# Start-up order on GpSimd and the first TensorE waits of the attention score pipeline

A Trainium2 kernel in raw Bass, reviewed for correctness before it was run.

## The reference

~~~python
import numpy as np
import jax
import jax.numpy as jnp
def _softmax(x, axis=-1):
    return jax.nn.softmax(x, axis=axis)
def _gelu(x):
    return jax.nn.gelu(x, approximate=True)
def _silu(x):
    return jax.nn.silu(x)
def _sigmoid(x):
    return jax.nn.sigmoid(x)
def _layernorm(x, axis=-1, eps=1e-05):
    m = jnp.mean(x, axis=axis, keepdims=True)
    v = jnp.var(x, axis=axis, keepdims=True)
    return (x - m) / jnp.sqrt(v + eps)
def _scatter_add(tgt, idx, src, axis=0):
    return tgt.at[idx].add(src)
def _segment_sum(src, seg, n):
    return jax.ops.segment_sum(src, seg, n)
kernel_name = 'mk_flamingo_gated_d1_seqx_r8_193534'
def setup_inputs(seed: int=0):
    np.random.seed(seed)
    _w = jnp.asarray
    def _rec_inputs():
        import jax
        import jax.numpy as jnp
        _rk = jax.random.key(seed)
        x = 7.22e-05 + 1 * jax.random.normal(jax.random.fold_in(_rk, 1), (16, 64, 256), jnp.float32)
        _lenS = 64 - jax.random.randint(jax.random.fold_in(_rk, 7), (16,), 0, max(1, 64 // 4) + 1, jnp.int32)
        _lenS2 = 64 - jax.random.randint(jax.random.fold_in(_rk, 8), (16,), 0, max(1, 64 // 4) + 1, jnp.int32)
        _ctx_2048P = jax.random.normal(jax.random.fold_in(_rk, 11), (16, 16, 256), jnp.float32)
        _ctx_2048c = jax.random.dirichlet(jax.random.fold_in(_rk, 511), 0.3 * jnp.ones((16,), jnp.float32), (16, 64))
        _ctx_2048t = jnp.einsum('bsk,bkd->bsd', _ctx_2048c, _ctx_2048P)
        _ctx_2048t = _ctx_2048t * jax.lax.rsqrt(jnp.mean(jnp.square(_ctx_2048t)) + 1e-12) * 0.953939
        ctx_2048 = 4.13588e-05 + 0.999923 * (_ctx_2048t + 0.3 * jax.random.normal(jax.random.fold_in(_rk, 611), (16, 64, 256), jnp.float32))
        _g = jax.random.normal(jax.random.fold_in(_rk, 9001), (2, 1), jnp.float32)
        _g = jnp.sign(_g) * jnp.maximum(jnp.abs(_g), 1.0) + (_g == 0) * 1.0
        g_xattn = _g[0]
        g_ffn = _g[1]
        return (x, ctx_2048, g_xattn, g_ffn)
    x, ctx_2048, g_xattn, g_ffn = _rec_inputs()
    def _L0_xattn_setup():
        import jax, jax.numpy as jnp
        import numpy as np
        N_HEAD = 8
        key = jax.random.key(seed)
        k1, k2, k3 = jax.random.split(key, 3)
        B, D, L = (4, 128, 256)
        q = jax.random.normal(k1, (B, D, L), dtype=jnp.float32)
        k = jax.random.normal(k2, (B, D, L), dtype=jnp.float32)
        v = jax.random.normal(k3, (B, D, L), dtype=jnp.float32)
        gamma = jnp.ones((), dtype=jnp.float32)
        return {'q': q, 'k': k, 'v': v, 'gamma': gamma}
    _L0_xattn_all = _L0_xattn_setup()
    _L0_xattn_in = {k: v for k, v in _L0_xattn_all.items() if k in ('gamma',)}
    del _L0_xattn_all
    def _L0_ffn_setup():
        import jax, jax.numpy as jnp
        import numpy as np
        EPS = 1e-05
        RMS_EPS = 1e-06
        def activation_quant(x, num_bits=8):
            qn = -2 ** (num_bits - 1)
            qp = 2 ** (num_bits - 1) - 1
            xf = x.astype(jnp.float32)
            s = qp / jnp.clip(jnp.max(jnp.abs(xf), axis=-1, keepdims=True), EPS, None)
            return (jnp.clip(jnp.round(xf * s), qn, qp) / s).astype(x.dtype)
        def weight_quant(w):
            wf = w.astype(jnp.float32)
            s = 1.0 / jnp.clip(jnp.mean(jnp.abs(wf)), EPS, None)
            return (jnp.clip(jnp.round(wf * s), -1.0, 1.0) / s).astype(w.dtype)
        def bit_linear(x, w):
            qx = x + jax.lax.stop_gradient(activation_quant(x) - x)
            qw = w + jax.lax.stop_gradient(weight_quant(w) - w)
            return jnp.einsum('bsh,oh->bso', qx, qw)
        def rms_norm(x, weight, eps=RMS_EPS):
            xf = x.astype(jnp.float32)
            var = jnp.mean(xf * xf, axis=-1, keepdims=True)
            return weight * (xf * jax.lax.rsqrt(var + eps)).astype(x.dtype)
        key = jax.random.key(seed)
        k1, k2, k3, k4 = jax.random.split(key, 4)
        B, S, H, I = (2, 256, 256, 1024)
        scale = 1.0 / np.sqrt(H)
        return {'x': jax.random.normal(k1, (B, S, H), dtype=jnp.float32), 'w_gate': jax.random.normal(k2, (I, H), dtype=jnp.float32) * scale, 'w_up': jax.random.normal(k3, (I, H), dtype=jnp.float32) * scale, 'w_down': jax.random.normal(k4, (H, I), dtype=jnp.float32) * (1.0 / np.sqrt(I)), 'ln_weight': jnp.ones((I,), dtype=jnp.float32)}
    _L0_ffn_all = _L0_ffn_setup()
    _L0_ffn_in = {k: v for k, v in _L0_ffn_all.items() if k in ('w_gate', 'w_up', 'w_down', 'ln_weight')}
    del _L0_ffn_all
    return {'x': x, 'ctx_2048': ctx_2048, 'g_xattn': g_xattn, 'g_ffn': g_ffn, 'L0_xattn_gamma': _L0_xattn_in['gamma'], 'L0_ffn_w_gate': _L0_ffn_in['w_gate'], 'L0_ffn_w_up': _L0_ffn_in['w_up'], 'L0_ffn_w_down': _L0_ffn_in['w_down'], 'L0_ffn_ln_weight': _L0_ffn_in['ln_weight']}
def reference(x, ctx_2048, g_xattn, g_ffn, L0_xattn_gamma, L0_ffn_w_gate, L0_ffn_w_up, L0_ffn_w_down, L0_ffn_ln_weight):
    import jax
    import jax.numpy as jnp
    def _L0_xattn_ref(q, k, v, gamma):
        import jax, jax.numpy as jnp
        import numpy as np
        N_HEAD = 8
        B, Dq, Lq = q.shape
        Dv, Lk = (v.shape[-2], v.shape[-1])
        h = N_HEAD
        dq = Dq // h
        dv = Dv // h
        qh = q.reshape(B, h, dq, Lq)
        kh = k.reshape(B, h, dq, Lk)
        vh = v.reshape(B, h, dv, Lk)
        scale = 1.0 / jnp.sqrt(jnp.asarray(dq, dtype=q.dtype))
        qk = jnp.einsum('bhdq,bhdl->bhql', qh, kh) * scale
        sm = jax.nn.softmax(qk, axis=-1)
        ret = jnp.einsum('bhql,bhdl->bhdq', sm, vh)
        ret = ret.reshape(B, Dv, Lq)
        return gamma * ret
    def _L0_ffn_ref(x, w_gate, w_up, w_down, ln_weight):
        import jax, jax.numpy as jnp
        import numpy as np
        EPS = 1e-05
        RMS_EPS = 1e-06
        def activation_quant(x, num_bits=8):
            qn = -2 ** (num_bits - 1)
            qp = 2 ** (num_bits - 1) - 1
            xf = x.astype(jnp.float32)
            s = qp / jnp.clip(jnp.max(jnp.abs(xf), axis=-1, keepdims=True), EPS, None)
            return (jnp.clip(jnp.round(xf * s), qn, qp) / s).astype(x.dtype)
        def weight_quant(w):
            wf = w.astype(jnp.float32)
            s = 1.0 / jnp.clip(jnp.mean(jnp.abs(wf)), EPS, None)
            return (jnp.clip(jnp.round(wf * s), -1.0, 1.0) / s).astype(w.dtype)
        def bit_linear(x, w):
            qx = x + jax.lax.stop_gradient(activation_quant(x) - x)
            qw = w + jax.lax.stop_gradient(weight_quant(w) - w)
            return jnp.einsum('bsh,oh->bso', qx, qw)
        def rms_norm(x, weight, eps=RMS_EPS):
            xf = x.astype(jnp.float32)
            var = jnp.mean(xf * xf, axis=-1, keepdims=True)
            return weight * (xf * jax.lax.rsqrt(var + eps)).astype(x.dtype)
        h = jax.nn.silu(bit_linear(x, w_gate)) * bit_linear(x, w_up)
        h = rms_norm(h, ln_weight)
        return bit_linear(h, w_down)
    x = x + jnp.tanh(g_xattn[0]) * _L0_xattn_ref(_layernorm(x, axis=-1), ctx_2048, ctx_2048, L0_xattn_gamma)
    x = x + jnp.tanh(g_ffn[0]) * _L0_ffn_ref(_layernorm(x, axis=-1), L0_ffn_w_gate, L0_ffn_w_up, L0_ffn_w_down, L0_ffn_ln_weight)
    return x
_drawn_inputs = setup_inputs
def setup_inputs(seed=0):
    import zlib
    import numpy as np
    out = dict(_drawn_inputs(seed))
    spreads = {'L0_ffn_ln_weight': (1.0, 0.2)}
    factors = {}
    for name, (base, spread) in spreads.items():
        noise = np.random.default_rng([zlib.crc32(name.encode()), seed]).standard_normal(out[name].shape)
        drawn = base * np.exp(spread * noise) if base else spread * noise
        out[name] = jnp.asarray(drawn.astype(out[name].dtype))
    for name, factor in factors.items():
        out[name] = (out[name] * factor).astype(out[name].dtype)
    return out
~~~

## The kernel before

This version passed the check below.

Parts that the change does not touch are left out, as marked.

~~~python
import concourse.bass as bass
from concourse import mybir
from contextlib import ExitStack
F32 = mybir.dt.float32
BF16 = mybir.dt.bfloat16
ALU = mybir.AluOpType
ACT = mybir.ActivationFunctionType
AX = mybir.AxisListType
P = 128
UNITS, ROWS, COLS = 16, 64, 256
HEADS, DH = 8, 8
INNER = 1024
TILES = UNITS * ROWS // P
KC = COLS // P
IC = INNER // P
BUFS = 4
LN_EPS, CLIP_EPS, RMS_EPS = 1e-5, 1e-5, 1e-6
QMAX = 127.0
ROUND = 1.5 * 2.0 ** 23
SHIFT_ROW = 96
TWO_ONES = 1.0 + 0x3F80 / 2.0 ** 23
LEAD = 5
ITERS = UNITS // BUFS
DMA = 16
FREE = 2
# ... lines 26 to 28 left out
def build(nc, xh_d, kh_d, vt_d, xtok_d, gx_d, gf_d, gamma_d, wg_d, wu_d, wd_d, lnw_d, scr_q, scr_k, scr_o, scr_i, out_d):
    ctx = ExitStack()
    with ctx:
        def sb(name, shape, dt):
            return ctx.enter_context(nc.sbuf_tensor(name, shape, dt))
        def ps(name, shape, dt):
            return ctx.enter_context(nc.psum_tensor(name, shape, dt))
        def sem(name):
            return ctx.enter_context(nc.semaphore(name))
        FREE_N = HEADS * COLS
        HALF = FREE_N // 2
# ... lines 40 to 45 left out
        qs = sb("qs", [P, BUFS, FREE_N], BF16)
        ks = sb("ks", [P, BUFS, FREE_N], BF16)
        zrow = sb("zrow", [2, FREE_N], BF16)
        vt = sb("vt", [P, KC, UNITS * ROWS], F32)
        vw = sb("vw", [P, 2, KC, HEADS, 32], F32)
# ... lines 51 to 117 left out
        pool_step = sem("pool_step"); q_clear = sem("q_clear"); k_clear = sem("k_clear")
        zero_set = sem("zero_set"); consts = sem("consts")
        stat = sem("stat"); mean_var = sem("mean_var"); var_eps = sem("var_eps"); rstd = sem("rstd")
        normed = sem("normed"); rq_done = sem("rq_done"); rk_done = sem("rk_done")
# ... lines 122 to 145 left out
        b_rstd = sem("b_rstd"); y_scale = sem("y_scale"); y_scaled = sem("y_scaled"); y_int = sem("y_int")
        h_turned = sem("h_turned"); h_copied = sem("h_copied"); down_done = sem("down_done")
        o_ready = sem("o_ready"); o_out = [sem("o_out0"), sem("o_out1")]
        passed = [sem(f"passed{n}") for n in range(4)]
        block = ctx.enter_context(nc.Block())
        STACK0 = [2 * DMA] * BUFS
        SHIFT = 2 * DMA
        STACK = 3 * DMA
        @block.sync
        def _(sp):
            for par in range(2):
                sp.sem_inc(o_out[par], DMA)
            for h in range(2):
                half = slice(h * HALF, (h + 1) * HALF)
                sp.dma_start(qf[:, half], xh_d[:, half]).then_inc(xh_in[h], DMA)
                sp.dma_start(kf[:, half], kh_d[:, half]).then_inc(kh_in[h], DMA)
            for n, g in enumerate((gx_d, gf_d, gamma_d)):
                sp.dma_start(gates[:, n:n + 1], g.rearrange("(a n) -> a n", a=1).to_broadcast((P, 1))).then_inc(gate_in, DMA)
            def part_to_dram(scr, at, src, n, h):
                half = slice(h * HALF, (h + 1) * HALF)
                sp.dma_start(scr[:, at, :, half], src[:, n, half]).then_inc(parts_out[h], DMA)
            def parts_to_dram(which, h):
                for key, n, done in which:
                    sp.wait_ge(done, h + 1)
                    if key:
                        part_to_dram(scr_k, n, kp, n, h)
                        if n < 2:
                            part_to_dram(scr_k, n + 3, kp, n, h)
                    else:
                        part_to_dram(scr_q, n, qp, n, h)
            parts = [(True, 0, k1_cast), (True, 1, k2_cast), (True, 2, k3_done),
                     (False, 0, q1_cast), (False, 1, q2_cast), (False, 2, q3_done)]
            def load_stack(unit, k, lo, n_cols, arrived):
                src = scr_q[bass.ds(unit, 1), :, :, lo:lo + n_cols].rearrange("o n d c -> (o n d) c")
                sp.dma_start(qs[0:9 * DH, k, lo:lo + n_cols],
                             bass.AP(src.tensor, src.offset, [[0, 3], [FREE_N, 3 * DH], [1, n_cols]])).then_inc(arrived, DMA)
                src = scr_k[bass.ds(unit, 1), :, :, lo:lo + n_cols].rearrange("o n d c -> (o n d) c")
                sp.dma_start(ks[0:9 * DH, k, lo:lo + n_cols],
                             bass.AP(src.tensor, src.offset, [[DH * FREE_N, 3], [FREE_N, 3 * DH], [1, n_cols]])).then_inc(arrived, DMA)
            parts_to_dram(parts, 0)
            parts_to_dram(parts[:1], 1)
            sp.wait_ge(q_clear, 1)
            sp.wait_ge(k_clear, 1)
            sp.wait_ge(parts_out[0], 8 * DMA)
            load_stack(0, 0, 0, HALF, first_in)
            parts_to_dram(parts[1:], 1)
            sp.wait_ge(parts_out[1], 8 * DMA)
            load_stack(0, 0, HALF, HALF, stack_in[0])
            for unit in range(1, BUFS):
                load_stack(unit, unit, 0, FREE_N, stack_in[unit])
            sp.dma_start(vt[:, :, :], vt_d.rearrange("(c p) n -> p c n", p=P)).then_inc(vt_in, DMA)
            def next_stack(i, k):
                sp.wait_ge(scored, i * 16 + 4 * (k + 1))
                sp.sem_inc(passed[3], 1)
                sp.dma_start(qs[SHIFT_ROW:SHIFT_ROW + 2, k, :], zrow[:, :]).then_inc(stack_in[k], DMA)
                load_stack(i * BUFS + (k + BUFS), k, 0, FREE_N, stack_in[k])
            def shift_rows(i, k):
                buf = k % BUFS
                sp.wait_ge(max_cut, i * BUFS + (k + 1))
                for n in range(2):
                    row = qs[SHIFT_ROW + n:SHIFT_ROW + n + 1, buf, :].rearrange("o (h q) -> o h q", q=P)
                    sp.dma_start(row, mp[:, n, :]).then_inc(shift_in[buf], DMA)
            def load_weight(n, w_d, chunks):
                sp.dma_start(wf[:, n, :].rearrange("p (c n) -> p c n", c=chunks),
                             w_d.rearrange("(c p) n -> p c n", p=P)).then_inc(w_in[n], DMA)
            shift_rows(0, 0)
            load_weight(0, wg_d, KC)
            load_weight(1, wu_d, KC)
            shift_rows(0, 1)
            load_weight(2, wd_d, IC)
            def inv_to_dram(i, m):
                sp.wait_ge(den_gated, i * 2 + (m + 1))
                sp.sem_inc(passed[3], 1)
                sp.dma_start(scr_i[bass.ds(i * 2 + m, 1)].rearrange("o p n -> (o p) n"),
                             inv[:, bass.ds(i * 2 + m, 1), :].rearrange("p o n -> p (o n)")).then_inc(inv_out[m % 2], DMA)
            def inv_by_token(i, m):
                par = m % 2
                sp.wait_ge(att_done, i * 2 + (m - 1 + FREE))
                sp.sem_inc(passed[3], 1)
                sp.wait_ge(inv_out[par], i * DMA + (m // 2 + 1) * DMA)
                sp.sem_inc(passed[3], 1)
                src = scr_i[bass.ds(i * 2 + m, 1)].rearrange("o p n -> (o p) n")
                src = bass.AP(src.tensor, src.offset, [[COLS, 2 * HEADS], [0, DH], [1, COLS]])
                sp.dma_start(invt[:, par, :], src).then_inc(inv_in[par], DMA)
            def turn(i, k, first, last):
                if not last:
                    next_stack(i, k)
                if k == 3 and not first:
                    inv_to_dram(i, -1)
                if not last or k + 2 < BUFS:
                    shift_rows(i, k + 2)
                if k == 0 and not first:
                    inv_to_dram(i, -2)
                if k == 1 and not first:
                    inv_by_token(i, -2)
                if k == 3 and not first:
                    inv_by_token(i, -1)
            for k in range(BUFS):
                turn(0, k, True, False)
                if k == 1:
                    sp.dma_start(x1[:, :, :], xtok_d.rearrange("(t p) n -> p t n", p=P)).then_inc(xtok_in, DMA)
                    sp.dma_start(lnw[:, :], lnw_d.rearrange("(a n) -> a n", a=1).to_broadcast((P, INNER))).then_inc(lnw_in, DMA)
            with sp.Fori(1, ITERS - 1) as i:
                for k in range(BUFS):
                    turn(i, k, False, False)
            for k in range(BUFS):
                turn(ITERS - 1, k, False, True)
            for m in range(2):
                inv_to_dram(ITERS - 1, m)
                inv_by_token(ITERS - 1, m)
            out_v = out_d.rearrange("(t p) n -> t p n", p=P)
            with sp.Fori(0, TILES // 2) as i:
                for par in range(2):
                    sp.wait_ge(o_ready, i * 2 + (par + 1 + FREE1))
                    sp.sem_inc(passed[3], 1)
                    sp.dma_start(out_v[bass.ds(i * 2 + par, 1)].rearrange("o p n -> (o p) n"), ot[:, par, :]).then_inc(o_out[par], DMA)
            for par in range(2):
                sp.wait_ge(o_out[par], (TILES // 2 + 1) * DMA)
        @block.gpsimd
        def _(pool):
            pool.sem_inc(att_done, FREE)
            steps = [0]
            def step(ins):
                steps[0] += 1
                ins.then_inc(pool_step, 1)
                pool.wait_ge(pool_step, steps[0])
            step(nc.gpsimd.memset(mhalf[:, :], -0.5))
            nc.gpsimd.memset(ks[64:P, :, :].bitcast(F32), 0.0).then_inc(k_clear, 1)
            pool.wait_ge(k_clear, 1)
            for h in range(2):
                pool.wait_ge(var_eps, h + 1)
                nc.gpsimd.tensor_tensor(rs[:, 4 * h:4 * h + 4], ve[:, 4 * h:4 * h + 4], mhalf[:, 0:4], ALU.pow).then_inc(rstd, 1)
                half = slice(h * HALF, (h + 1) * HALF)
                pool.wait_ge(rk_done, h + 1)
                nc.gpsimd.tensor_tensor(kp[:, 2, half], rk[:, half], high_half(rk[:, half]), ALU.subtract).then_inc(k3_done, 1)
            step(nc.gpsimd.memset(zrow[:, :].bitcast(F32), 0.0))
            nc.gpsimd.memset(ks[SHIFT_ROW:SHIFT_ROW + 2, :, :].bitcast(F32), TWO_ONES).then_inc(consts, 1)
            pool.wait_ge(consts, 1)
            step(nc.gpsimd.memset(ones[:, :], 1.0))
            for m in (ident, identb):
                step(nc.gpsimd.memset(m[:, :], 0.0))
                nc.gpsimd.affine_select(out=m[:, :], in_=m[:, :], compare_op=ALU.not_equal, fill=1.0,
                                        base=0, pattern=[[-1, P]], channel_multiplier=1).then_inc(consts, 1)
            step(nc.gpsimd.memset(vw[:, :, :, :, :], 0.0))
            for buf in range(2):
                for a in range(2):
                    step(nc.gpsimd.memset(vw[:, buf, :, 4 * a:4 * a + 4, 16 * a + 8:16 * a + 16], 1.0))
            pool.wait_ge(vt_in, DMA)
            def fill_values(unit, buf):
                for c in range(KC):
                    for a in range(2):
                        dst = vw[:, buf, c, 4 * a:4 * a + 4, 16 * a:16 * a + 8]
                        src = vt[:, c, bass.ds(unit * ROWS, ROWS)].rearrange("p (g a d) -> p g a d", a=2, d=DH)[:, :, a, :]
                        nc.gpsimd.tensor_copy(dst, src).then_inc(v_filled, 1)
            for unit in range(2):
                fill_values(unit, unit)
            def send(i, k):
                pool.wait_ge(o_copied, i * BUFS + (k + 1 + FREE1))
                pool.sem_inc(passed[0], 1)
                pool.dma_start(scr_o[bass.ds(i * BUFS + k, 1)].rearrange("o p n -> (o p) n"), osb[:, k % 2, :]).then_inc(sums_out[k % 2], DMA)
            def fetch(i, k):
                r, tile, unit = k % 2, i * 2 + k // 2, i * BUFS + k
                pool.wait_ge(sums_out[r], i * 2 * DMA + (k // 2 + 1) * DMA)
                pool.sem_inc(osb_free, 1)
                base = scr_o[bass.ds(unit, 1)].rearrange("o p n -> (o p) n")
                pool.dma_start(num[ROWS * r:ROWS * (r + 1), bass.ds(tile, 1), :].rearrange("p o n -> p (o n)"),
                               bass.AP(base.tensor, base.offset, [[2 * DH * COLS, HEADS], [COLS, DH], [1, COLS]])).then_inc(shipped[r], DMA)
                base = scr_o[bass.ds(unit, 1), DH:DH + 1].rearrange("o p n -> (o p) n")
                pool.dma_start(den[ROWS * r:ROWS * (r + 1), bass.ds(tile, 1), :].rearrange("p o n -> p (o n)"),
                               bass.AP(base.tensor, base.offset, [[2 * DH * COLS, HEADS], [COLS // DH, DH], [1, COLS // DH]])).then_inc(shipped[r], DMA)
            def refill(i, k):
                pool.wait_ge(pv_done, i * 8 + (2 * (k + 1) + FREE))
                fill_values(i * BUFS + (k + 2), k % 2)
            def add_attention(i, m):
                tile, par = i * 2 + m, m % 2
                att = num[:, bass.ds(tile, 1), :].rearrange("p o n -> p (o n)")
                xin = x1[:, bass.ds(tile, 1), :].rearrange("p o n -> p (o n)")
                pool.wait_ge(inv_in[par], i * DMA + (m // 2 + 1) * DMA)
                pool.sem_inc(passed[0], 1)
                nc.gpsimd.tensor_tensor(att, att, invt[:, par, :], ALU.mult).then_inc(att_done, 1)
                pool.wait_ge(att_done, i * 2 + (m + 1 + FREE))
                pool.sem_inc(passed[0], 1)
                nc.gpsimd.tensor_tensor(xin, xin, att, ALU.add).then_inc(finished, 1)
            def rstd_x(n, t0, count):
                pool.wait_ge(a_var, n + 1)
                nc.gpsimd.tensor_tensor(rs2[:, t0:t0 + count], ve2[:, t0:t0 + count], mhalf[:, 0:count], ALU.pow).then_inc(a_rstd, 1)
            def turn(i, k, first, last):
                if not last or k + 2 < BUFS:
                    refill(i, k)
                send(i, k)
                if not (first and k == 0):
                    fetch(i, k - 1)
                if k >= 2 and not first:
                    add_attention(i, k - 4)
            for k in range(BUFS):
                turn(0, k, True, False)
            pool.wait_ge(xtok_in, DMA)
            with pool.Fori(1, ITERS - 1) as i:
                for k in range(BUFS):
                    turn(i, k, False, False)
            for k in range(BUFS):
                if k == 1:
                    rstd_x(0, 0, 4)
                turn(ITERS - 1, k, False, True)
            fetch(ITERS - 1, BUFS - 1)
            def rstd_h(t, par):
                pool.wait_ge(b_var, t + 1)
                nc.gpsimd.tensor_tensor(rh[:, par:par + 1], vh[:, par:par + 1], mhalf[:, 0:1], ALU.pow).then_inc(b_rstd, 1)
            def weigh(t, par, first):
                pool.wait_ge(z_done, t * 2 + 2)
                if not first:
                    pool.wait_ge(y_max, t - 1)
                nc.gpsimd.tensor_tensor(y[:, par, :], z[:, par, :, :].rearrange("p a n -> p (a n)"), lnw[:, :], ALU.mult).then_inc(y_done, 1)
            def scale_y(t, par, first):
                pool.wait_ge(y_scale, t + 1)
                if not first:
                    pool.wait_ge(y_int, t)
                pool.sem_inc(passed[0], 1)
                nc.gpsimd.tensor_scalar(yr, y[:, par, :], sh[:, par:par + 1], ROUND, ALU.mult, ALU.add).then_inc(y_scaled, 1)
                pool.wait_ge(y_scaled, t + 1)
            def period(t, m, lo, hi):
                par = m % 2
                if m - 1 >= lo and m - 1 < hi:
                    rstd_h(t + (m - 1), 1 - par)
                if m < hi:
                    weigh(t + m, par, lo == 0 and m < 2)
                if m - 1 >= lo and m - 1 < hi:
                    scale_y(t + (m - 1), 1 - par, lo == 0 and m - 1 < 1)
            pool.wait_ge(lnw_in, DMA)
            rstd_x(1, 4, 2)
            period(0, 0, 0, TILES)
            add_attention(ITERS, -2)
            period(0, 1, 0, TILES)
            add_attention(ITERS, -1)
            period(0, 2, 0, TILES)
            rstd_x(2, 6, 2)
            period(0, 3, 0, TILES)
            with pool.Fori(2, TILES // 2) as i:
                for m in range(2):
                    period(i * 2, m, -9, 99)
            period(0, TILES, 0, TILES)
        @block.scalar
        def _(act):
            act.sem_inc(exp_done, FREE)
            act.sem_inc(osb_free, FREE)
            act.sem_inc(o_copied, FREE1)
            def cast(dst, n, src, h, ready, at, done):
                half = slice(h * HALF, (h + 1) * HALF)
                act.wait_ge(ready, at)
                nc.scalar.activation(dst[:, n, half], high_half(src[:, half]), ACT.Copy).then_inc(done, 1)
            cast(kp, 0, kf, 0, kh_in[0], DMA, k1_cast)
            cast(kp, 0, kf, 1, kh_in[1], DMA, k1_cast)
            for h in range(2):
                cast(kp, 1, rk, h, rk_done, h + 1, k2_cast)
                cast(qp, 0, qf, h, normed, 4 * (h + 1), q1_cast)
                cast(qp, 1, rq, h, rq_done, h + 1, q2_cast)
            act.wait_ge(gate_in, 3 * DMA)
            nc.scalar.activation(tg[:, :], gates[:, 0:2], ACT.Tanh).then_inc(tanhed, 1)
            def exps(i, b):
                act.wait_ge(pv_done, i * 8 + (b + 1))
                for pair in range(2):
                    act.wait_ge(scored, i * 16 + (2 * b + pair + 1))
                    slot = 4 * (b % 2) + 2 * pair
                    nc.scalar.activation(pr[:, slot:slot + 2, :, :].rearrange("p h c n -> p h (c n)"), s2[pair][:, :, :],
                                         ACT.Exp, scale=float(DH) ** -0.5).then_inc(exp_done, 1)
            def copy_sums(i, k):
                r = k % 2
                act.wait_ge(osb_free, i * BUFS + (k + 1))
                act.wait_ge(pv_done, i * 8 + (2 * k + 2 + FREE))
                nc.scalar.activation(osb[:, r, :], ob[:, r, :], ACT.Copy).then_inc(o_copied, 1)
            def cast_maxima(i, k):
                first = isinstance(i, int) and i == 0 and k == 0
                act.wait_ge(max_turned, i * BUFS + (k + 1))
                if not first:
                    act.wait_ge(shift_in[(k - 1) % BUFS], i * SHIFT + ((k - 1) // BUFS + 1) * SHIFT)
                nc.scalar.activation(mp[:, 0, :], mtb[0:2 * HEADS, 0:P], ACT.Copy).then_inc(max_cast, 1)
            def sum_weight(n):
                act.wait_ge(w_in[n], DMA)
                nc.scalar.activation(wt[:, n, :], wf[:, n, :], ACT.Abs, accum_out=wsum[:, n:n + 1]).then_inc(w_abs, 1)
# ... lines 425 to 617 left out
                dve.wait_ge(w_rounded, 4 + n)
                nc.vector.tensor_scalar(wf[:, n, :], wf[:, n, :], ROUND - 1.0, ROUND + 1.0, ALU.max, ALU.min).then_inc(w_cut, 1)
                dve.wait_ge(w_cut, n + 1)
                nc.vector.tensor_scalar(wt[:, n, :], wf[:, n, :], -ROUND, None, ALU.add).then_inc(w_ready, 1)
            cast_weight(0)
            invert(ITERS - 1, -1)
            quantise_x(0, 0, 4)
            cast_weight(1)
            invert(ITERS - 1, 0)
            cast_weight(2)
            def gate_up(t, par, first):
                for h in range(2):
                    dve.wait_ge(silued, t * 2 + (h + 1))
                    if not first and h == 0:
                        dve.wait_ge(squared, t - 1)
                        dve.wait_ge(y_done, t - 1)
                    nc.vector.tensor_tensor(z[:, par, h, :], s2[h][:, 1, :], sg[:, h, :], ALU.mult).then_inc(z_done, 1)
            def max_h(t, par):
                dve.wait_ge(y_done, t + 1)
                nc.vector.tensor_reduce(ym[:, par:par + 1], y[:, par, :], axis=AX.X, op=ALU.max,
                                        apply_absolute_value=True).then_inc(y_max, 1)
            def scale_h(t, par):
                n = (lambda m: t * 4 + m)
                col = slice(par, par + 1)
                dve.wait_ge(b_rstd, t + 1)
                nc.vector.tensor_scalar(fh[:, col], rh[:, col], usc[:, bass.ds(t, 1)], None, ALU.mult).then_inc(b_step, 1)
                dve.wait_ge(y_max, t + 1)
                dve.wait_ge(b_step, n(1))
                nc.vector.tensor_scalar(ah[:, col], ym[:, col], fh[:, col], CLIP_EPS, ALU.mult, ALU.max).then_inc(b_step, 1)
                dve.wait_ge(b_step, n(2))
                nc.vector.reciprocal(rc[:, col], ah[:, col]).then_inc(b_step, 1)
                nc.vector.tensor_scalar(osc[:, col], ah[:, col], cd[:, :], None, ALU.mult).then_inc(b_step, 1)
                dve.wait_ge(b_step, n(4))
                nc.vector.tensor_scalar(sh[:, col], rc[:, col], fh[:, col], QMAX, ALU.mult, ALU.mult).then_inc(y_scale, 1)
            def copy_ht(t):
                dve.wait_ge(h_turned, t + (1 + FREE1))
                dve.wait_ge(down_done, t + FREE1)
                nc.vector.tensor_copy(ht[:, :, :], htp).then_inc(h_copied, 1)
            def result(t, par, stored):
                dve.wait_ge(down_done, t + (1 + FREE1))
                dve.wait_ge(o_out[par], stored)
                xin = x1[:, bass.ds(t, 1), :].rearrange("p o n -> p (o n)")
                nc.vector.scalar_tensor_tensor(out=ot[:, par, :], in0=op_, scalar=osc[:, par:par + 1], in1=xin,
                                               op0=ALU.mult, op1=ALU.add).then_inc(o_ready, 1)
            def period(i, m, lo, hi):
                t, par = i * 2, m % 2
                if m < hi:
                    gate_up(t + m, par, lo == 0 and m < 2)
                if m - 1 >= lo and m - 1 < hi:
                    max_h(t + (m - 1), 1 - par)
                if m - 3 >= lo and m - 3 < hi:
                    result(t + (m - 3), 1 - par, i * DMA + ((m - 3) // 2 + 1) * DMA)
                if m - 1 >= lo and m - 1 < hi:
                    scale_h(t + (m - 1), 1 - par)
                if m - 2 >= lo and m - 2 < hi:
                    copy_ht(t + (m - 2))
            period(0, 0, 0, TILES)
            stats_x(1, 4, 2)
            quantise_x(1, 4, 2)
            invert(ITERS - 1, 1)
            period(0, 1, 0, TILES)
            period(0, 2, 0, TILES)
            stats_x(2, 6, 2)
            period(0, 3, 0, TILES)
            quantise_x(2, 6, 2)
            with dve.Fori(2, TILES // 2) as i:
                for m in range(2):
                    period(i, m, -9, 99)
            for m in range(TILES, TILES + 3):
                period(0, m, 0, TILES)
        @block.tensor
        def _(pe):
            pe.sem_inc(pv_done, FREE)
            pe.sem_inc(h_turned, FREE1)
            pe.sem_inc(down_done, FREE1)
            def buf_of(b):
                return b // 2 % BUFS
            def columns(stack, b, j, c):
                return stack[:, buf_of(b), j * COLS + c * P:j * COLS + (c + 1) * P]
            def head(stack, b, j):
                return stack[:, buf_of(b), j * COLS:(j + 1) * COLS]
            def score_for_max(i, b, h):
                start = isinstance(i, int) and i == 0 and b == 0
                j = 4 * (b % 2) + h
                if start and h == 0:
                    pe.wait_ge(first_in, 2 * DMA)
                elif h == 0 and (b % 2 == 0 or isinstance(i, int) and i == 0 and b == 1):
                    pe.wait_ge(stack_in[buf_of(b)], i * STACK + (b // 8 * STACK + STACK0[buf_of(b)]))
                if not (start and h < 2):
                    pe.wait_ge(max_taken, i * 32 + (4 * b + h - 1))
                for c in range(KC):
                    mm = nc.tensor.matmul(mb[h % 2][:, c * COLS:(c + 1) * COLS], columns(qs, b, j, c), head(ks, b, j),
                                          start=True, stop=True)
                mm.then_inc(max_scored, 1)
            def score(i, b, h):
                j = 4 * (b % 2) + h
                pair = h // 2
                if h == 0 and b % 2 == 0:
                    pe.wait_ge(shift_in[buf_of(b)], i * SHIFT + (b // 8 + 1) * SHIFT)
                if h % 2 == 0:
                    pe.wait_ge(exp_done, i * 16 + (2 * b + pair + 1))
                for c in range(KC):
                    mm = nc.tensor.matmul(s2[pair][:, h % 2, c * COLS:(c + 1) * COLS], columns(ks, b, j, c), head(qs, b, j),
                                          start=True, stop=True)
                if h % 2:
                    mm.then_inc(scored, 1)
            def values(i, b, c):
                unit, a = b // 2, b % 2
                r = unit % 2
                if c == 0:
                    pe.wait_ge(exp_done, i * 16 + (2 * b + 2 + FREE))
                if a == 0 and c == 0:
                    pe.wait_ge(v_filled, i * 16 + 4 * (unit + 1))
                    pe.wait_ge(o_copied, i * 4 + (unit + 1))
                for g in range(4):
                    mm = nc.tensor.matmul(ob[32 * g:32 * g + 32, r, :], vw[:, r, c, 4 * a + g, :],
                                          pr[:, 4 * (b % 2) + g, c, :],
                                          start=(a == 0 and c == 0), stop=(a == 1 and c == KC - 1))
                if c == KC - 1:
                    mm.then_inc(pv_done, 1)
            def turn_maxima(i, k):
                if not (isinstance(i, int) and i == 0 and k == 0):
                    pe.wait_ge(max_cut, i * 4 + k)
                pe.wait_ge(max_taken, i * 32 + 8 * (k + 1))
                nc.tensor.transpose(mtb[0:2 * HEADS, 0:P], mx[:, k % 2, :], ident[:, :]).then_inc(max_turned, 1)
            def batch(i, b, more_max, more_scores, turn):
                for h in range(4):
                    if more_max:
                        score_for_max(i, b + LEAD, h)
                    if more_scores:
                        score(i, b + 1, h)
                    if h % 2:
                        values(i, b, h // 2)
                    if turn and h == 0:
                        turn_maxima(i, b // 2 + 2)
            pe.wait_ge(consts, 3)
            pe.wait_ge(q_clear, 1)
            pe.wait_ge(k_clear, 1)
            for b in range(LEAD):
                for h in range(4):
                    score_for_max(0, b, h)
                if b % 2:
                    turn_maxima(0, b // 2)
            for h in range(4):
                score(0, 0, h)
            for b in range(8):
                if b == 7:
                    pe.wait_ge(max_cut, LEAD)
                    pe.wait_ge(w_abs, 3)
                    nc.tensor.matmul(wsp, ones[:, :], wsum[:, :], start=True, stop=True).then_inc(w_summed, 1)
                    pe.wait_ge(w_stat, 1)
                batch(0, b, True, True, b % 2 == 1)
            with pe.Fori(1, ITERS - 1) as i:
                for b in range(8):
                    batch(i, b, True, True, b % 2 == 1)
            for b in range(8):
                batch(ITERS - 1, b, b + LEAD < 8, b < 7, b % 2 == 1 and b // 2 + 2 < BUFS)
            def turn_x(t, first):
                pe.wait_ge(x_int, t + 1)
                if not first:
                    pe.wait_ge(x_copied, t)
                for c in range(KC):
                    mm = nc.tensor.transpose(xtp[:, c, :], xi[:, t, c * P:(c + 1) * P] if isinstance(t, int)
                                             else xi[:, bass.ds(t, 1), c * P:(c + 1) * P].rearrange("p o n -> p (o n)"), identb[:, :])
                mm.then_inc(x_turned, 1)
            def gate_up(t, first):
                pe.wait_ge(x_copied, t + 1)
                for h in range(2):
                    if not first:
                        pe.wait_ge(z_done, t * 2 + (h - 1))
                    for n, w in enumerate((wgt, wut)):
                        for c in range(KC):
                            mm = nc.tensor.matmul(s2[h][:, n, :], xt[:, c, :], w[:, c, h * 512:(h + 1) * 512],
                                                  start=(c == 0), stop=(c == KC - 1))
                    mm.then_inc(gu_done, 1)
            def turn_h(t):
                pe.wait_ge(y_int, t + 1)
                pe.wait_ge(h_copied, t + FREE1)
                for c in range(IC):
                    mm = nc.tensor.transpose(htp[:, c, :], yi[:, c * P:(c + 1) * P], identb[:, :])
                mm.then_inc(h_turned, 1)
            def down(t):
                pe.wait_ge(h_copied, t + (1 + FREE1))
                pe.wait_ge(o_ready, t + FREE1)
                for c in range(IC):
                    mm = nc.tensor.matmul(op_, ht[:, c, :], wdt[:, c, :], start=(c == 0), stop=(c == IC - 1))
                mm.then_inc(down_done, 1)
            def period(t, m, lo, hi):
                if m + 1 < hi:
                    gate_up(t + (m + 1), False)
                if m - 2 >= lo and m - 2 < hi:
                    turn_h(t + (m - 2))
                if m + 2 < hi:
                    turn_x(t + (m + 2), False)
                if m - 2 >= lo and m - 2 < hi:
                    down(t + (m - 2))
            turn_x(0, True)
            pe.wait_ge(w_ready, 2)
            gate_up(0, True)
            turn_x(1, False)
            for m in range(2):
                period(0, m, 0, TILES)
            pe.wait_ge(w_ready, 3)
            with pe.Fori(1, TILES // 2 - 1) as i:
                for m in range(2):
                    period(i * 2, m, -9, 99)
            for m in range(TILES - 2, TILES + 2):
                period(0, m, 0, TILES)
def kernel(**inputs):
    import numpy as np
    import concourse.bacc as bacc
    from concourse.bass_utils import run_bass_kernel_spmd as run
    a = {k: np.asarray(v) for k, v in inputs.items()}
    def by_head_row(t):
        return t.reshape(UNITS, HEADS // 2, 2, DH, COLS).transpose(0, 3, 2, 1, 4).reshape(P, HEADS * COLS)
    arrays = {
        "xh": by_head_row(a["x"]),
        "kh": by_head_row(a["ctx_2048"]),
        "vt": a["ctx_2048"].transpose(2, 0, 1).reshape(COLS, UNITS * ROWS),
        "xtok": a["x"].reshape(UNITS * ROWS, COLS),
        "gx": a["g_xattn"].reshape(1),
        "gf": a["g_ffn"].reshape(1),
        "gamma": a["L0_xattn_gamma"].reshape(1),
        "wg": a["L0_ffn_w_gate"].T,
        "wu": a["L0_ffn_w_up"].T,
        "wd": a["L0_ffn_w_down"].T,
        "lnw": a["L0_ffn_ln_weight"],
    }
    arrays = {"in_" + k: np.ascontiguousarray(v) for k, v in arrays.items()}
    nc = bacc.Bacc("TRN2", target_bir_lowering=False, num_devices=1)
    args = [nc.dram_tensor(k, v.shape, mybir.dt.from_np(v.dtype), kind="ExternalInput").ap() for k, v in arrays.items()]
    scratch = [nc.dram_tensor("scr_q", (UNITS, 3, DH, HEADS * COLS), BF16, kind="Internal").ap(),
               nc.dram_tensor("scr_k", (UNITS, 5, DH, HEADS * COLS), BF16, kind="Internal").ap(),
               nc.dram_tensor("scr_o", (UNITS, P, COLS), F32, kind="Internal").ap(),
               nc.dram_tensor("scr_i", (TILES, P, COLS // DH), F32, kind="Internal").ap()]
    out = nc.dram_tensor("out_x", (UNITS * ROWS, COLS), F32, kind="ExternalOutput").ap()
    build(nc, *args, *scratch, out)
    r = run(nc, [arrays], core_ids=[0])
    return r.results[0]["out_x"].reshape(UNITS, ROWS, COLS)
~~~

## The change

The change lets TensorE begin the first score matmuls for the row maxima sooner. GpSimd writes the two shift rows of ones in `ks` right after the first half of the key remainder. It builds the identity matrices and `zrow` afterwards. TensorE waits at first only for those ones (`consts` at 1), and asks for the identities (`consts` at 3) just before the first transpose that uses them.

~~~diff
--- before.py
+++ after.py
@@ -277,16 +277,17 @@
                 nc.gpsimd.tensor_tensor(rs[:, 4 * h:4 * h + 4], ve[:, 4 * h:4 * h + 4], mhalf[:, 0:4], ALU.pow).then_inc(rstd, 1)
                 half = slice(h * HALF, (h + 1) * HALF)
                 pool.wait_ge(rk_done, h + 1)
                 nc.gpsimd.tensor_tensor(kp[:, 2, half], rk[:, half], high_half(rk[:, half]), ALU.subtract).then_inc(k3_done, 1)
-            step(nc.gpsimd.memset(zrow[:, :].bitcast(F32), 0.0))
-            nc.gpsimd.memset(ks[SHIFT_ROW:SHIFT_ROW + 2, :, :].bitcast(F32), TWO_ONES).then_inc(consts, 1)
+                if h == 0:
+                    nc.gpsimd.memset(ks[SHIFT_ROW:SHIFT_ROW + 2, :, :].bitcast(F32), TWO_ONES).then_inc(consts, 1)
             pool.wait_ge(consts, 1)
             step(nc.gpsimd.memset(ones[:, :], 1.0))
             for m in (ident, identb):
                 step(nc.gpsimd.memset(m[:, :], 0.0))
                 nc.gpsimd.affine_select(out=m[:, :], in_=m[:, :], compare_op=ALU.not_equal, fill=1.0,
                                         base=0, pattern=[[-1, P]], channel_multiplier=1).then_inc(consts, 1)
+            step(nc.gpsimd.memset(zrow[:, :].bitcast(F32), 0.0))
             step(nc.gpsimd.memset(vw[:, :, :, :, :], 0.0))
             for buf in range(2):
                 for a in range(2):
                     step(nc.gpsimd.memset(vw[:, buf, :, 4 * a:4 * a + 4, 16 * a + 8:16 * a + 16], 1.0))
@@ -749,15 +750,16 @@
                     if h % 2:
                         values(i, b, h // 2)
                     if turn and h == 0:
                         turn_maxima(i, b // 2 + 2)
-            pe.wait_ge(consts, 3)
+            pe.wait_ge(consts, 1)
             pe.wait_ge(q_clear, 1)
             pe.wait_ge(k_clear, 1)
             for b in range(LEAD):
                 for h in range(4):
                     score_for_max(0, b, h)
                 if b % 2:
+                    pe.wait_ge(consts, 3)
                     turn_maxima(0, b // 2)
             for h in range(4):
                 score(0, 0, h)
             for b in range(8):
~~~

## The check

The check is the build for the chip, then a run in the instruction-level simulator with its race detector on. The run must end, and the outputs must be finite and agree with the reference within bounds. The ways it can end:

A. it passes
B. a data race: two accesses to the same memory (SBUF, PSUM or DRAM) that nothing orders, a PSUM bank conflict among them
C. a semaphore race: a wait that different increments can meet, or an increment or clear that is not ordered with a wait and can change what the wait sees
D. deadlock or hang: instructions wait on each other for ever, whether the build finds the cycle, the simulator stops, or the run times out
E. NaN or inf turns up in an output or on the way
F. wrong values: finite, but they differ from the reference by more than the check allows
G. a read of memory that was never written or still holds another tile's data, or an access out of bounds
H. the build refuses the kernel: no space, an operand or instruction that the hardware rules do not allow, or a check of the builder such as low-precision accumulation
I. the chip stops the program with an error

## The review, before the run

**`zrow`, the place that deserves the least trust.** GpSimd writes it. SP reads it in `next_stack` through `sp.dma_start(qs[SHIFT_ROW:SHIFT_ROW + 2, k, :], zrow[:, :])`. Before the change the write preceded every `consts` increment, so TensorE's wait for 3 covered it. Now the memset follows the last `consts` increment, and that chain is gone.

Another chain has to replace it:
- The earliest reader is `next_stack(0, 0)`, behind `scored >= 4`.
- `score` increments `scored` at h = 1 and h = 3, so the fourth increment comes from `score(0, 1, 3)` inside `batch(0, 0, ...)`.
- In that batch `values(0, 0, 0)` runs at h = 1, before h = 3. It has a == 0 and c == 0, so it executes `pe.wait_ge(v_filled, i * 16 + 4 * (unit + 1))`, a wait for 4.
- The four increments come from `fill_values(0, 0)`. GpSimd issues it after `step(nc.gpsimd.memset(zrow...))`, and `step` waits for completion through `pool_step`.

The order is therefore zrow, `pool_step`, `v_filled`, TensorE, `scored`, SP. Later trips follow from it.

**`ks` shift rows.** The zero memset of `ks[64:P]` is followed by `pool.wait_ge(k_clear, 1)`, so writing ones to rows 96 and 97 at h == 0 is ordered after it. SP's `load_stack` writes rows 0 to 71 only, which are disjoint partitions. TensorE reads all 128 rows behind `consts >= 1`, `k_clear` and `q_clear`. The memset covers all four buffers and nothing rewrites these rows in the code shown.

**`consts` counts.** The visible increments are three: the ones memset, then the two `affine_select` instructions. `pool.wait_ge(consts, 1)` precedes the later two, so only the memset can bring the count to 1. The count of 3 needs both identities.

**`ident`, `identb`, `ones`.** The first use of `ident` is `turn_maxima(0, 0)` at b = 1, directly behind the new `pe.wait_ge(consts, 3)`. The `ones` matmul at b == 7 and the `identb` transposes come later in TensorE order. `ones` completes through `step` before either identity.

**Earlier TensorE start.**
- Batch 0 reads heads 0 to 3, columns 0 to 1023, which is exactly `HALF`. It sits behind `first_in >= 2 * DMA`. The second-half load, which may still be in flight, writes columns from 1024.
- Batch 1 waits for `stack_in[0]` at 2 * DMA. Batches 2 to 4 wait for `stack_in[1]` or `stack_in[2]`.
- The `mb` banks keep their hand-off through `max_taken >= 4b + h - 1`.

**Buffers that leaned on the old wait.** The matmuls of b = 0 can now reach VectorE before GpSimd has finished its h = 1 work. Until the first transpose, this should release only max reductions, which fill `mx`. `mp`, `pr`, the shift DMAs and the `wf` loads all follow `max_turned`, and so follow `consts >= 3`. A fault would need `mx` to share bytes with a start-up buffer. The declarations are not shown, but `mx` is small, so sharing is unlikely.

**Deadlock.** The GpSimd loop waits for `var_eps` and `rk_done`, and later for `vt_in`. The visible producers need nothing from the first transposes, because SP issues the `vt` load before `shift_rows(0, 0)`. TensorE needs up to `max_taken >= 6` to finish b = 1, and VectorE gets its inputs without the identities. TensorE's waits became weaker or later, and no new cycle appears.

**Legality and numerics.** The moved memsets keep their shapes, dtypes and start partitions. `TWO_ONES` is the same packed pair of bf16 ones. In the first use of each `qs` buffer the maxima matmuls see zero shift rows from `q_clear`, as before. No arithmetic changes.

Chances: A 89%, B 4%, C 1%, D 2%, E 1%, F 1%, G 1%, H 1%, I 0%.

Forecast: A

## The result

The version failed with a data race.

~~~text
RaceCondition: Serialization hazard (Pool instruction with Q7 core 6 writing SBUF partitions 96-111 then Pool instruction with Q7 core 0 writing SBUF partitions 96-111): the earlier instruction is Pool instruction #9 and engine Pool is only synchronized with Pool instructions through #6 when the current instruction issues; two Q7 cores both reading, or both writing, the same 16 SBUF partitions at the same time can corrupt data and hang the Pool engine (seen on trn2 hardware). Make the Pool engine wait for the earlier instruction's completion before it issues the current one.
Earlier instruction:
I-361 :  PL TensorTensor wait:S[rk_done]>=1 out=[dt.bfloat16@kp_set+4096:[[6144, 128], [1, 1024]]] in=[dt.float32@rk_set:[[2048, 128], [1, 1024]], dt.bfloat16@rk_set+1:[[4096, 128], [2, 1024]]] op=AluOpType.subtract  update:S[k3_done]++1
Current instruction:
I-362 :  PL Memset out=[dt.float32@ks_set+393216:[[4096, 2], [1, 4096]]] mode=Const constant=1065369472  update:S[consts]++1
~~~

## The repair

A later version passed the same check. Against the failing version:

~~~diff
--- before.py
+++ after.py
@@ -273,20 +273,21 @@
             nc.gpsimd.memset(ks[64:P, :, :].bitcast(F32), 0.0).then_inc(k_clear, 1)
             pool.wait_ge(k_clear, 1)
             for h in range(2):
                 pool.wait_ge(var_eps, h + 1)
                 nc.gpsimd.tensor_tensor(rs[:, 4 * h:4 * h + 4], ve[:, 4 * h:4 * h + 4], mhalf[:, 0:4], ALU.pow).then_inc(rstd, 1)
                 half = slice(h * HALF, (h + 1) * HALF)
                 pool.wait_ge(rk_done, h + 1)
                 nc.gpsimd.tensor_tensor(kp[:, 2, half], rk[:, half], high_half(rk[:, half]), ALU.subtract).then_inc(k3_done, 1)
                 if h == 0:
+                    pool.wait_ge(k3_done, 1)
                     nc.gpsimd.memset(ks[SHIFT_ROW:SHIFT_ROW + 2, :, :].bitcast(F32), TWO_ONES).then_inc(consts, 1)
-            pool.wait_ge(consts, 1)
+                    pool.wait_ge(consts, 1)
             step(nc.gpsimd.memset(ones[:, :], 1.0))
             for m in (ident, identb):
                 step(nc.gpsimd.memset(m[:, :], 0.0))
                 nc.gpsimd.affine_select(out=m[:, :], in_=m[:, :], compare_op=ALU.not_equal, fill=1.0,
                                         base=0, pattern=[[-1, P]], channel_multiplier=1).then_inc(consts, 1)
             step(nc.gpsimd.memset(zrow[:, :].bitcast(F32), 0.0))
             step(nc.gpsimd.memset(vw[:, :, :, :, :], 0.0))
             for buf in range(2):
                 for a in range(2):
~~~

## Why

**The two instructions.** I-361 is the h = 0 trip of `nc.gpsimd.tensor_tensor(kp[:, 2, half], rk[:, half], ...)`. It writes 128 partitions at offset 4096 in a row of 6144, which is `kp[:, 2, ...]`, first half. I-362 is the moved `nc.gpsimd.memset(ks[SHIFT_ROW:SHIFT_ROW + 2, :, :].bitcast(F32), TWO_ONES)`. Its offset 393216 is 96 rows of 4096 float32, and it writes two partitions.

**The clash.** The two write different tensors, so no byte is shared. What they share is the block of partitions 96-111. The message assigns that block to Q7 core 6 in the subtract and to Q7 core 0 in the memset. This fits a split over the cores that counts from an instruction's start partition: a memset of two rows from 96 falls to the first core. That rule is inferred from the message. The Trainium skill's "GPSIMD Engine Reference" gives core 6 partitions 96-111 for ordinary compute.

**Nothing waits between them.** The same page says that a core starts the next Pool instruction as soon as its own share of the last one is done, and that consecutive Pool instructions are no barrier. In the h = 0 trip the subtract ends with `.then_inc(k3_done, 1)`, and the memset follows at once. GpSimd never waits for `k3_done`. Core 0 can finish partitions 0-15 of the subtract and begin the memset while core 6 is still writing 96-111. Hence "only synchronized with Pool instructions through #6" against instruction #9. Matching those two numbers to source lines exactly is not needed and not settled.

**Why the old order passed.** `step(nc.gpsimd.memset(zrow[:, :].bitcast(F32), 0.0))` stood between the last subtract and this memset. `step` waits for completion. An instruction completes only when all eight cores have finished, so that wait covered the subtract as well. Moving `zrow` to the end and the memset into the loop removed it.

**The repair.** `pool.wait_ge(k3_done, 1)` removes the reported pair. Only the subtract increments `k3_done` in the code shown, and at h = 0 the value 1 can come only from that trip. GpSimd therefore issues the memset after all cores have finished the subtract.

The second line moves `pool.wait_ge(consts, 1)` into the `if h == 0` block. It is not needed for the printed message. It closes the other side of the memset. In the failing version the next Pool work was the h = 1 trip, with the `rs` power and then a subtract over 128 partitions. There core 6 could write 96-111 while core 0 was still in the memset. `var_eps` and `rk_done` do not visibly wait for the memset. The check stopped before that pair, so whether it would have been reported is not run. The moved wait still precedes the `ones` memset and both `affine_select` instructions, so the `consts` counts keep their meaning.

This is a cure and not a silencing: both lines make the engine wait for real completion, which is what the message asks for. The repair leaves the `zrow` move and TensorE's split wait alone, and that version passed, so neither had to be undone once the waits stood around the memset.

## On a chip

The tool message says that this overlap can corrupt data and hang the Pool engine and that it was seen on trn2 hardware, so harm on a chip is possible when the two cores meet in time. The Trainium skill's "GPSIMD Engine Reference" supports the missing barrier and reports measured stale reads across cores, but it does not describe the case of two writes. No run of this kernel on a chip is shown.

## The review in hindsight

The forecast was A, with 4% on B. The statement "so writing ones to rows 96 and 97 at h == 0 is ordered after it" is true, but the check of the Pool queue stopped there. Among Pool instructions it compared the memset only with the earlier memset of the same bytes. It did not ask which Pool instruction now stands directly in front of it, and so left the pair with the subtract unexamined.

The review also saw that the `zrow` line had moved, but weighed only the readers of `zrow`. It did not ask what else the wait inside `step` had been holding back.

The code gave the cue. The subtract covers all 128 partitions and ends in `.then_inc(k3_done, 1)` with no GpSimd wait, and the next line writes two rows from partition 96. The sibling memset of `ks[64:P, :, :]`, which also starts above partition 0, is followed directly by `pool.wait_ge(k_clear, 1)`. That the clash applies to two writes of different tensors, with the core counted from the start partition, comes from the tool message, the last part by inference.

The tracing of `zrow` through `v_filled` and the `consts` counts raised no false alarm: the repaired version keeps both moves and passed.

## What to carry to other kernels

When a GpSimd instruction is moved, look at the Pool instructions on both sides of its new place, as far as the nearest wait for completion each way and not just the adjacent ones. Before removing or moving a line that waits for its own completion, ask which earlier instructions that wait also covered. The Trainium skill's "GPSIMD Engine Reference" states the ground for this: consecutive Pool instructions do not synchronise the eight cores.
